# A change to a kernel

A Trainium2 kernel in raw Bass. Each change is traced through the code before it is run; then its result is given, and at the end why.

## The inputs

From the reference program:

~~~python
kernel_name = 'mk_conv_preact_d2_conv_nchw256_7aa2aa'
~~~

The reference program's inputs, by name, type and shape:

~~~text
x: float32 [8, 256, 128, 128]
L0_conv_w_embed: float32 [256, 256, 4, 4]
L0_conv_b_embed: float32 [256]
L0_conv_cpb_w1: float32 [512, 2]
L0_conv_cpb_b1: float32 [512]
L0_conv_cpb_w2: float32 [8, 512]
L0_conv_w_qkv: float32 [768, 256]
L0_conv_b_qkv: float32 [768]
L0_conv_w_proj: float32 [256, 256]
L0_conv_b_proj: float32 [256]
L0_conv_w_unembed: float32 [256, 256, 4, 4]
L0_conv_b_unembed: float32 [256]
L1_conv_w1: float32 [64, 256]
L1_conv_w2: float32 [256, 64]
~~~

## The kernel

This version passes the check below. Parts that the changes do not touch are left out, as marked.

~~~python
import concourse.bass as bass
from concourse import mybir
from contextlib import ExitStack
B, C, H, W = 8, 256, 128, 128
PT = 4
HP, WP_ = H // PT, W // PT
N = HP * WP_
NH_, HD = 8, 32
HID = C // 4
CPB = 512
REL = 2 * HP - 1
UB = (2 * HP - PT) * WP_
GN_EPS = 1e-5
def build(nc, a, plane_sums):
# ... lines 15 to 19 left out
    d_wu = nc.dram_tensor("split_unembed", [2, 4, 2, 128, 2, 2, 2, 128], f32, kind="Internal").ap()
    d_tab = nc.dram_tensor("bias_table", [2, NH_, REL * REL], f32, kind="Internal").ap()
# ... lines 22 to 26 left out
    with ctx:
        def region(*layouts):
            seen, most = {}, 0
            for layout in layouts:
                with ExitStack() as piece:
                    size = 0
                    for name, shape, dt in layout:
                        seen[name] = piece.enter_context(nc.sbuf_tensor(name, shape, dt))
                        k = 2 if dt == bf16 else 4
                        for s in shape[1:]:
                            k *= s
                        size += (k + 31) // 32 * 32
                    most = max(most, size)
            ctx.enter_context(nc.sbuf_tensor("hold_" + layouts[0][0][0], [128, most // 4], f32))
            return seen
        r = region(
# ... lines 43 to 46 left out
            [("raw", [128, 2, UB], f32), ("raw_h", [128, 2, UB], f32r), ("raw_l", [128, 2, UB], f32r),
             ("rel", [3, REL * REL], f32), ("hid", [128, 2, 512], f32), ("tab", [NH_, REL * REL], f32),
             ("tab_rev", [NH_, REL * REL], f32), ("cpb1", [3, CPB], f32), ("cpb2", [128, 4, NH_], f32),
             ("raw_m", [128, 2, UB], bf16), ("ident0", [128, 128], f32)])
        x1, bias_t, q_stack, k_stack = r["x1"], r["bias_t"], r["q_stack"], r["k_stack"]
        qk, qk_h, qk_l = r["qk"], r["qk_h"], r["qk_l"]
        pro = r
# ... lines 54 to 75 stand in the diff
        cos_h = sb("cos_h", [128, 32])
        bn = sb("bn", [128, 32, 6])
        neg_max = sb("neg_max", [16, 128], f32r)
        mx = sb("mx", [128, 2, 16])
        vec = sb("vec", [128, 64])
        b_embed, b_un, b_proj, b_v = (vec[:, 2 * i:2 * i + 2] for i in range(4))
# ... lines 82 to 86 left out
        spec = vec[:, 32:40].rearrange("p (o f) -> p o f", f=4)
# ... lines 88 to 91 left out
        mean, gneg = vec[:, 60:62], vec[:, 62:64]
        PS = [ctx.enter_context(nc.psum_tensor(f"wide{i}", [128, 1024], f32)) for i in range(3)]
        PB = [ctx.enter_context(nc.psum_tensor(f"bank{i}", [128, 512], f32)) for i in range(2)]
        small = PS[2]
        def sem(name):
            return ctx.enter_context(nc.semaphore(name))
        s = {}
# ... lines 99 to 111 stand in the diff
        block = ctx.enter_context(nc.Block())
        def positive(count):
            return not isinstance(count, int) or count > 0
        def max_tiles(step):
            return min(16, 2 * (step + 1) if step < 4 else step + 5)
# ... lines 117 to 135 left out
        def _(sp):
            def const(dst, src):
                sp.dma_start(dst, src).then_inc(s["const_in"], 16)
# ... lines 139 to 152 left out
            def raw_load(n):
                sl = n % 2
# ... lines 155 to 159 left out
                if n < 16:
                    w = a["w_embed"] if n < 8 else a["w_unembed"]
                    ch, p = divmod(n % 8, 4)
# ... lines 163 to 167 left out
                for i in range(4):
                    src = bass.AP(d_tab.tensor, ((1 - t) * NH_ + h) * REL * REL + i * REL,
# ... lines 170 to 172 left out
            def raw_store(n):
                sl = n % 2
# ... lines 175 to 178 left out
                hl = (pro["raw_h"][:, sl, :].bitcast(f32), pro["raw_l"][:, sl, :].bitcast(f32))
                ch, p = divmod(n % 8, 4)
                for t in range(2):
# ... lines 182 to 184 left out
                    elif n < 16:
                        src = hl[t][:, 0:1024].rearrange("c (q o k) -> c q o k", o=2, k=128)
# ... lines 187 to 190 left out
                    elif n < RAW_LOW:
                        sp.dma_start(d_bt[n - 16, :, t, :], hl[t]).then_inc(inc, 16)
                    elif t == 0:
                        sp.dma_start(d_mt[n - RAW_LOW], pro["raw_m"][:, sl, :]).then_inc(inc, 16)
# ... lines 195 to 204 left out
            for sl in range(2):
                sp.wait_ge(s[f"raw_out{sl}"], raw_out_total(sl, RAW))
            def load_stats(b, k):
                if k >= 2:
                    sp.wait_ge(s["chunk_done"], 16 * b + k - 1)
# ... lines 210 to 212 left out
                ch, kk = divmod(k, 8)
                src = x[b, ch * 128:ch * 128 + 128, kk * 16:kk * 16 + 16, :]
                sp.dma_start(dst.rearrange("c (h w) -> c h w", w=W), src).then_inc(inc, 16)
            def load_embed_x(b, k):
                if k >= 2:
                    sp.wait_ge(s["split_done"], 32 * b + 2 * (k - 2) + 2)
                else:
                    sp.wait_ge(s["chunk_done"], 16 * b + 15 + k)
                dst, inc = xs[:, k % 2, :], s[f"xs_in{k % 2}"]
                (ch, p), nh = divmod(k // 2, 4), k % 2
                src = xv[b, ch * 128:ch * 128 + 128, nh * 16:nh * 16 + 16, p, :]
                sp.dma_start(dst.rearrange("c (h w) -> c h w", w=W), src).then_inc(inc, 16)
            def load_embed_w(b, w):
                i, qp = divmod(w, 2)
# ... lines 227 to 249 stand in the diff
                        load_embed_w(b, 0)
                        load_embed_w(b, 1)
                    if k < 14:
                        load_embed_w(b, k + 2)
                        load_embed_w(b, k + 3)
                load_embed_x(b, k)
            def load_max_t(b, h):
                if h >= 2:
                    sp.wait_ge(s["max_done"], 64 * b + 8 * (h - 1))
                sp.dma_start(max_t[h % 2][:, :], d_mt[h]).then_inc(s[f"maxt_in{h % 2}"], 16)
            def load_bias(b, j):
                if j >= 2:
                    sp.wait_ge(s["score_mm"], 64 * b + 16 * (j - 1))
                for hd in range(2):
                    sp.dma_start(bias_t[:, j % 2, hd, :, :].bitcast(f32), d_bt[2 * j + hd]).then_inc(s[f"bias_in{j % 2}"], 16)
            def attention(b, nxt):
                sp.wait_ge(s["split_used"], 32 * b + 32)
                sp.dma_start(w_qkv[:, :, :], a["w_qkvt"].rearrange("(k p) o -> p k o", p=128)).then_inc(s["wqkv_in"], 16)
                sp.dma_start(w_proj[:, :, :], a["w_projt"].rearrange("(k p) o -> p k o", p=128)).then_inc(s["wqkv_in"], 16)
                if positive(128 * b):
                    sp.wait_ge(s["out_done"], 128 * b)
# ... lines 271 to 277 left out
                        for j in range(4):
                            sp.dma_start(stack[32 * t:32 * t + 32, 4 * (i % 2) + j, :].bitcast(f32),
                                         parts[t][32 * j:32 * j + 32, i, :].bitcast(f32)).then_inc(s["stack_in"], 16)
                sp.wait_ge(s["stack_in"], 768 * b + 768)
# ... lines 282 to 290 stand in the diff
                    if j in (1, 2):
                        load_bias(b, j + 1)
# ... lines 293 to 300 stand in the diff
                        load_un_w(b, 2)
                        load_un_w(b, 3)
                        sp.wait_ge(s["prob_used"], 64 * b + 64)
                        sp.wait_ge(s["max_done"], 64 * b + 64)
                    elif i >= 2:
                        load_un_w(b, 2 * i)
                        load_un_w(b, 2 * i + 1)
                    oh, p = divmod(i, 4)
                    sp.dma_start(x1r[:, oh, p], xv[b, oh * 128:oh * 128 + 128, :, p, :]).then_inc(s[f"xr_in{i}"], 16)
            def store(b, j):
                sp.wait_ge(s["final_done"], 8 * b + j + 1)
                oh, qt = divmod(j, 4)
# ... lines 313 to 322 stand in the diff
                embed(0, k)
            def batch(b, nxt):
                attention(b, nxt)
                unembed(b)
# ... lines 327 to 335 stand in the diff
        @block.gpsimd
        def _(pool):
            nc.gpsimd.memset(power, -0.5).then_inc(s["power_done"], 1)
            pool.wait_ge(s["power_done"], 1)
            def attention(b, nxt):
                pool.wait_ge(s["split_used"], 32 * b + 32)
# ... lines 342 to 344 left out
                if positive(128 * b):
                    pool.wait_ge(s["out_done"], 128 * b)
# ... lines 347 to 350 left out
            def rstd_x(b):
                pool.wait_ge(s["veps_done"], b + 1)
                nc.gpsimd.tensor_tensor(rstd, veps, power, ALU.pow).then_inc(s["rstd_done"], 1)
            def tail(b):
                pool.wait_ge(s["veps1_done"], b + 1)
                nc.gpsimd.tensor_tensor(rstd1, veps, power, ALU.pow).then_inc(s["rstd1_done"], 1)
                pool.wait_ge(s["gate_done"], b + 1)
                pool.nop().then_inc(s["passed"], 1)
                for j in range(8):
                    oh, qt = divmod(j, 4)
                    part = x1[:, oh, 4096 * qt:4096 * qt + 4096]
                    nc.gpsimd.tensor_scalar(part, part, scale1[:, oh:oh + 1], shift1[:, oh:oh + 1],
                                            ALU.mult, ALU.add).then_inc(s["final_done"], 1)
# ... lines 364 to 369 left out
        def _(act):
            act.wait_ge(s["const_in"], 16 * 13)
            nc.scalar.activation(ident[:, :], pro["ident0"][:, :], ACT.Identity).then_inc(s["ident_done"], 1)
            nc.scalar.activation(b_qks[:, 0:2], b_qk[:, 0:2], ACT.Identity, scale=SCALE).then_inc(s["ident_done"], 1)
            nc.scalar.activation(b_qks[:, 2:4], b_qk[:, 2:4], ACT.Identity).then_inc(s["ident_done"], 1)
            for n in range(RAW):
                sl = n % 2
                act.wait_ge(s[f"raw_in{sl}"], raw_in_total(n))
                if n >= 2:
                    act.wait_ge(s[f"raw_out{sl}"], raw_out_total(sl, n - 1))
                w = raw_width(n)
                dst = (pro["raw_h"] if n < RAW_LOW else pro["raw_m"])[:, sl, 0:w]
                nc.scalar.activation(dst, raw_part(n), ACT.Identity).then_inc(s["raw_h_done"], 1)
                if n < 16:
                    for i in range(2):
# ... lines 385 to 389 left out
                        nc.scalar.activation(pro["hid"][:, m % 2, 0:nb], PB[m % 2][:, 0:nb], ACT.Relu)\
                            .then_inc(s["hid_done"], 1)
            def normalise(b, k):
                sl, ch = k % 2, k // 8
                if k == 0:
                    act.wait_ge(s["coef_done"], b + 1)
# ... lines 396 to 401 stand in the diff
                    nc.scalar.activation(z[:, oh, :], PS[oh][:, :], ACT.Identity, bias=b_embed[:, oh:oh + 1])\
                        .then_inc(s["z_done"], 1)
                if positive(128 * b):
                    act.wait_ge(s["out_done"], 128 * b)
                for i in range(4):
                    act.wait_ge(s["qk_mm"], 4 * b + i + 1)
                    nc.scalar.activation(qk[:, i, :], PS[i % 2][:, :], ACT.Identity, bias=b_qks[:, i:i + 1],
                                         scale=SCALE if i < 2 else 1.0).then_inc(s["qk_done"], 1)
                for i in range(2):
                    act.wait_ge(s["v_mm"], 2 * b + i + 1)
# ... lines 412 to 447 stand in the diff
                    nc.scalar.activation(hidden, small[0:HID, 16:20], ACT.Relu).then_inc(s["hid1_done"], 1)
                else:
# ... lines 450 to 468 stand in the diff
            for k in range(16):
                normalise(0, k)
            def batch(b, nxt):
                attention(b)
                after(b, nxt)
            batches(act, batch)
        @block.vector
        def _(dve):
            def link(ins, name, value):
                ins.then_inc(s[name], 1)
                dve.wait_ge(s[name], value)
            dve.wait_ge(s["const_in"], 16 * 13)
            for n in range(RAW_LOW):
                sl = n % 2
                dve.wait_ge(s["raw_h_done"], n + 1)
                if n >= 2:
                    dve.wait_ge(s[f"raw_out{sl}"], raw_out_total(sl, n - 1))
                w = raw_width(n)
                nc.vector.tensor_tensor(pro["raw_l"][:, sl, 0:w], raw_part(n),
                                        pro["raw_h"][:, sl, 0:w].bitcast(f32), ALU.subtract).then_inc(s["raw_l_done"], 1)
# ... lines 489 to 498 left out
            nc.vector.tensor_tensor(b_proj, small[:, 0:2], b_proj, ALU.add).then_inc(s["prep"], 1)
            def stats_sum(b, k):
                sl, ch = k % 2, k // 8
                dve.wait_ge(s[f"xs_in{sl}"], 16 * (16 * b + k // 2 + 1))
                for i in range(4):
                    ins = nc.vector.bn_stats(bn[:, 4 * (k % 8) + i, :], xs[:, sl, 512 * i:512 * i + 512])
                ins.then_inc(s["chunk_done"], 1)
                if k % 8 == 7:
                    dve.wait_ge(s["chunk_done"], 16 * b + k + 1)
                    dve.nop().then_inc(s["passed"], 1)
                    link(nc.vector.bn_aggr(mv[:, ch, :], bn[:, :, :].rearrange("p n t -> p (n t)")),
                         "stat_done", 2 * b + ch + 1)
# ... lines 511 to 523 left out
                nc.vector.scalar_tensor_tensor(shift, mean, -1.0, rstd, ALU.mult, ALU.mult).then_inc(s["coef_done"], 1)
            def split(b, e):
                k, qp = divmod(e, 2)
                sl, hs = k % 2, e % 2
                src = xs[:, sl, :].rearrange("c (t q) -> c q t", q=PT)[:, 2 * qp:2 * qp + 2, :]
# ... lines 529 to 538 left out
            def attention(b, nxt):
# ... lines 540 to 544 left out
                def maximum(j, t):
# ... lines 546 to 550 left out
                    if positive(64 * b + 16 * j + t):
                        dve.wait_ge(s["max_done"], 64 * b + 16 * j + t)
                        dve.nop().then_inc(s["passed"], 1)
                    nc.vector.tensor_tensor_reduce(
                        out=dump[:, :], in0=PS[2][:, :], in1=max_t[h % 2][:, off:off + N], scale=1.0, scalar=-3.0e38,
                        op0=ALU.add, op1=ALU.max, accum_out=mx[:, j % 2, t:t + 1]).then_inc(s["max_done"], 1)
                def negate(j):
                    dve.wait_ge(s["tr_mm"], 4 * b + j + 1)
                    if positive(16 * (4 * b + j)):
                        dve.wait_ge(s["nmax_in"], 16 * (4 * b + j))
                    nc.vector.tensor_scalar(neg_max[:, :], PS[2][0:16, 0:128], -1.0, None, ALU.mult)\
                        .then_inc(s["nmax_done"], 1)
                def normalise(j, nh):
                    dve.wait_ge(s["prob_used"], 64 * b + 16 * j + 8 * nh + 8)
# ... lines 565 to 567 left out
                    for hd in range(2):
                        h = 2 * j + hd
                        ins = nc.vector.tensor_tensor(
                            z[32 * (h % 4):32 * (h % 4) + 32, h // 4, 512 * nh:512 * nh + 512],
                            PB[nh][64 * hd:64 * hd + 32, :], rows[64 * hd + 32:64 * hd + 64, :], ALU.mult)
                    ins.then_inc(s["o_done"], 1)
# ... lines 574 to 576 left out
                for j in range(4):
                    done = 0
                    for step in range(16):
                        if j < 3:
                            want = max_tiles(step)
                            while done < want:
                                maximum(j + 1, done)
                                done += 1
                        if step == 2 and j > 0:
                            normalise(j - 1, 1)
                        if step == 10:
# ... lines 588 to 595 stand in the diff
                for oh in range(2):
                    dve.wait_ge(s["z2h_done"], 2 * b + oh + 1)
                    nc.vector.scalar_tensor_tensor(z2[:, 1, oh, :], PS[oh][:, :], b_proj[:, oh:oh + 1],
                                                   z2[:, 0, oh, :].bitcast(f32), ALU.add, ALU.subtract)\
                        .then_inc(s["z2_done"], 1)
            def unembed(b):
                for g in range(32):
                    oh, p, q = g // 16, g // 4 % 4, g % 4
                    if q == 0:
                        dve.wait_ge(s[f"xr_in{g // 4}"], 16 * (b + 1))
                    dve.wait_ge(s["un_mm"], 32 * b + g + 1)
# ... lines 607 to 612 stand in the diff
                            ins = nc.vector.bn_stats(bn[:, 8 * p + i, :], x1r[:, oh, p, 4 * i:4 * i + 4, :])
                        ins.then_inc(s["bn_done"], 1)
                        dve.wait_ge(s["bn_done"], 8 * b + g // 4 + 1)
                        dve.nop().then_inc(s["passed"], 1)
                        if p == 3:
                            link(nc.vector.bn_aggr(mv[:, oh, :], bn[:, :, :].rearrange("p n t -> p (n t)")),
                                 "mv1_done", 2 * b + oh + 1)
            def gate_part(b, step):
# ... lines 621 to 623 left out
                elif step == 1:
                    group_var(b, "gv1_mm", "veps1_done", 6)
                elif step == 2:
                    dve.wait_ge(s["sums_in"], 16 * 32 * (b + 1))
                    dve.wait_ge(s["rstd1_done"], b + 1)
                    for n in range(8):
                        oh, f = divmod(n, 4)
# ... lines 631 to 640 stand in the diff
                elif step == 3:
                    dve.wait_ge(s["y2_mm"], b + 1)
                    link(nc.vector.tensor_reduce(gsum, small[:, 24:32].rearrange("p (o f) -> p o f", f=4), AX.X, ALU.add),
                         "gate_link", 5 * b + 1)
                    nc.vector.tensor_scalar(gneg, gsum, -0.25, 80.0, ALU.mult, ALU.min).then_inc(s["spec_done"], 1)
                else:
                    dve.wait_ge(s["gexp_done"], b + 1)
                    link(nc.vector.tensor_scalar(gexp, gexp, 1.0, None, ALU.add), "gate_link", 5 * b + 2)
                    link(nc.vector.reciprocal(gate, gexp), "gate_link", 5 * b + 3)
                    link(nc.vector.tensor_tensor(gr, gate, rstd1, ALU.mult), "gate_link", 5 * b + 4)
                    link(nc.vector.tensor_scalar(scale1, gr, 1.0, None, ALU.add), "gate_link", 5 * b + 5)
                    nc.vector.scalar_tensor_tensor(shift1, mean, -1.0, gr, ALU.mult, ALU.mult).then_inc(s["gate_done"], 1)
            def after(b, nxt):
                for k in range(16):
# ... lines 655 to 661 stand in the diff
            coefficients(0)
            for e in range(32):
                split(0, e)
            def batch(b, nxt):
                attention(b, nxt)
# ... lines 667 to 670 left out
        def _(pe):
# ... lines 672 to 674 left out
            for n in range(16):
                for i in range(2):
# ... lines 677 to 681 left out
                    nc.tensor.matmul(PB[m % 2][:, 0:nb], pro["cpb1"][:, 128 * kt:128 * kt + 128],
                                     pro["rel"][:, 512 * cb:512 * cb + nb], start=True, stop=True).then_inc(s["hid_mm"], 1)
# ... lines 684 to 689 left out
            for oh in range(2):
                for ch in range(2):
                    ins = nc.tensor.matmul(small[:, oh:oh + 1], w_proj[:, ch, 128 * oh:128 * oh + 128], b_v[:, ch:ch + 1],
                                           start=ch == 0, stop=ch == 1)
            ins.then_inc(s["bp_mm"], 1)
            def tiny(after_, value, rhs, col, done):
                pe.wait_ge(s[after_], value)
                nc.tensor.matmul(small[:, col:col + 2], group[:, :], rhs, start=True, stop=True).then_inc(s[done], 1)
            def embed_sub(b, e):
                k, qp = divmod(e, 2)
# ... lines 700 to 707 left out
                wr = w_ring[:, w % 4, :].rearrange("c (t q o) -> c t q o", t=2, o=C)
                for q in range(2):
                    for oh in range(2):
                        for t, (wt, xt) in enumerate(((0, 0), (0, 1), (1, 0))):
                            ins = nc.tensor.matmul(PS[oh][:, 512 * nh:512 * nh + 512], wr[:, wt, q, 128 * oh:128 * oh + 128],
# ... lines 713 to 716 left out
            def attention(b, nxt):
                pe.wait_ge(s["z_done"], 2 * b + 2)
                pe.wait_ge(s["wqkv_in"], 32 * b + 48)
                for i in range(4):
# ... lines 721 to 723 left out
                    for nh in range(2):
                        for ch in range(2):
                            ins = nc.tensor.matmul(PS[i % 2][:, 512 * nh:512 * nh + 512], w_qkv[:, ch, col:col + 128],
                                                   z[:, ch, 512 * nh:512 * nh + 512], start=ch == 0, stop=ch == 1)
                    ins.then_inc(s["qk_mm"], 1)
                for i in range(2):
                    pe.wait_ge(s["qk_done"], 4 * b + 3 + i)
                    for t in range(4):
                        mt = 4 * i + t
                        for ch in range(2):
                            ins = nc.tensor.matmul(PS[i][:, 256 * t:256 * t + 256], z[:, ch, 128 * mt:128 * mt + 128],
                                                   w_qkv[:, ch, 512:768], start=ch == 0 , stop=ch == 1)
                    ins.then_inc(s["v_mm"], 1)
                def score_max(j, t):
# ... lines 738 to 741 left out
                    for mh in range(2):
                        ins = nc.tensor.matmul(PS[2][:, 512 * mh:512 * mh + 512], q_stack[0:96, h, 128 * nt:128 * nt + 128],
# ... lines 744 to 747 left out
                    nc.tensor.transpose(PS[2][0:16, 0:128], mx[:, j % 2, :], ident[:, :].bitcast(f32)).then_inc(s["tr_mm"], 1)
                def scores(j, step):
# ... lines 750 to 753 left out
                    else:
                        pe.wait_ge(s["v_done"], 2 * b + 2)
                    off = (HP - 4 - 4 * mt) * WP_ + 512 * nh
                    for hd in range(2):
                        h = 2 * j + hd
                        at = PS[n % 2][:, 512 * hd:512 * hd + 512]
                        nc.tensor.matmul(at, k_stack[0:97, h, 128 * mt:128 * mt + 128],
                                         q_stack[0:97, h, 512 * nh:512 * nh + 512], start=True, stop=False)
                        for t in range(2):
                            ins = nc.tensor.matmul(at, ident[:, :], bias_t[:, j % 2, hd, t, off:off + 512],
                                                   start=False, stop=t == 1)
                    ins.then_inc(s["score_mm"], 1)
                def values(j, step):
                    nh, mt = divmod(step, 8)
                    n = 16 * j + step
                    pe.wait_ge(s["exp_done"], 64 * b + n + 1)
                    if mt == 0 and n >= 16:
                        pe.wait_ge(s["o_done"], 8 * b + 2 * (j - 1) + nh + 1)
                    for hd in range(2):
                        ins = nc.tensor.matmul(PB[nh][64 * hd:64 * hd + 64, :], v[:, mt, 2 * j + hd, :],
                                               prob[:, n % 2, 512 * hd:512 * hd + 512], start=mt == 0, stop=mt == 7)
                    ins.then_inc(s["prob_used"], 1)
# ... lines 776 to 781 left out
                for j in range(4):
                    pe.wait_ge(s[f"bias_in{j % 2}"], 32 * (2 * b + j // 2 + 1))
                    pe.wait_ge(s["nmax_in"], 16 * (4 * b + j + 1))
                    done = 0
                    for step in range(16):
                        scores(j, step)
                        if j < 3:
# ... lines 789 to 794 stand in the diff
                        if step or j:
# ... lines 796 to 801 stand in the diff
                    tiny("stat_done", 2 * b + 4, mv[:, :, 0], 0, "gm_mm")
                    tiny("dev_done", 4 * b + 8, var, 2, "gv_mm")
                pe.wait_ge(s["o_done"], 8 * b + 8)
                for oh in range(2):
                    for nh in range(2):
                        for ch in range(2):
                            ins = nc.tensor.matmul(PS[oh][:, 512 * nh:512 * nh + 512], w_proj[:, ch, 128 * oh:128 * oh + 128],
                                                   z[:, ch, 512 * nh:512 * nh + 512], start=ch == 0, stop=ch == 1)
                    ins.then_inc(s["proj_mm"], 1)
# ... lines 811 to 817 stand in the diff
                    pe.wait_ge(s["x1_done"], 32 * b + g - 1)
                pe.wait_ge(s[f"w_in{sl}"], 16 * (8 * b + 4 + w // 4 + 1))
                wr = w_ring[:, sl, :].rearrange("c (t k q o) -> c t k q o", t=2, k=2, q=2)
                for nh in range(2):
                    for ch in range(2):
                        for t, (wt, zt) in enumerate(((0, 0), (0, 1), (1, 0))):
                            ins = nc.tensor.matmul(PS[g % 2][:, 512 * nh:512 * nh + 512], wr[:, wt, ch, q % 2, :],
                                                   z2[:, zt, ch, 512 * nh:512 * nh + 512],
# ... lines 826 to 841 stand in the diff
                elif step == 1:
# ... lines 843 to 849 stand in the diff
                else:
                    pe.wait_ge(s["hid1_done"], b + 1)
                    for oh in range(2):
                        ins = nc.tensor.matmul(small[:, 24 + 4 * oh:28 + 4 * oh], mlp2[:, 128 * oh:128 * oh + 128], hidden,
# ... lines 854 to 871 stand in the diff
            tiny("dev_done", 4, var, 2, "gv_mm")
            for e in range(32):
                embed_sub(0, e)
            def batch(b, nxt):
                attention(b, nxt)
                after(b, nxt)
            batches(pe, batch)
def kernel(**inputs):
# ... lines 880 to 889 left out
    g = {k: np.asarray(v) for k, v in inputs.items()}
    c = np.ascontiguousarray
    def columns(vec):
        return c(vec.reshape(-1, 128).T)
    ah, aw = dct_rows(H), dct_rows(W)
# ... lines 895 to 900 stand in the diff
        "w_embed": c(g["L0_conv_w_embed"].transpose(1, 2, 3, 0)).reshape(C, PT, PT * C),
        "w_unembed": c(g["L0_conv_w_unembed"].transpose(0, 2, 3, 1)).reshape(C, PT, PT * C),
        "w_qkvt": c(g["L0_conv_w_qkv"].T), "w_projt": c(g["L0_conv_w_proj"].T),
        "b_embed": columns(g["L0_conv_b_embed"]), "b_unembed": columns(g["L0_conv_b_unembed"]),
        "b_proj": columns(g["L0_conv_b_proj"]), "b_v": columns(g["L0_conv_b_qkv"][2 * C:]),
        "b_qk": columns(g["L0_conv_b_qkv"][:2 * C]),
        "cpb_w1t": c(g["L0_conv_cpb_w1"].T), "cpb_b1": g["L0_conv_cpb_b1"].reshape(1, CPB),
        "cpb_w2t": c(g["L0_conv_cpb_w2"].T),
# ... lines 909 to 915 stand in the diff
    aps = {k: nc.dram_tensor("in_" + k, v.shape, mybir.dt.from_np(v.dtype), kind="ExternalInput").ap()
           for k, v in arrays.items()}
    aps["out"] = nc.dram_tensor("x_out", (B, C, H, W), mybir.dt.float32, kind="ExternalOutput").ap()
    build(nc, aps, sums)
    res = run_bass_kernel_spmd(nc, [{"in_" + k: v for k, v in arrays.items()}], core_ids=[0])
    return res.results[0]["x_out"]
~~~

## The check

Each version is built for the chip and then run in the instruction-level simulator with its race detector on. The run must end, and the outputs must be finite and agree with the reference within bounds. A version can fail by a data race, a semaphore race, a deadlock, NaN or inf, wrong values, a read of memory that it has not written, or a refusal by the build. The simulator fills memory that was never written with NaN and refuses most reads of bytes that still belong to an earlier tile. The race detector takes semaphore waits and drains, with what follows from them, as order. Queue order serves between TensorE's matmuls and transposes, except in the row-tile case below; on another engine it does not order a compute instruction's write after an earlier compute instruction's read, whatever the distance. It also counts as data races, when nothing orders them, two engines on one PSUM bank and 32-partition quadrant, reads included; two matmuls from different row tiles of one tiling mode into one bank and quadrant; and two Pool instructions in which different Q7 cores both read or both write the same 16 partitions, the cores being counted from each operand's start partition. A wait on an engine's compute instruction covers its earlier compute instructions. Most reads of SBUF or PSUM bytes last written under another tensor's name are refused, padding included.

## Change 1, to the kernel above

~~~diff
--- before.py
+++ after.py
@@ -54,22 +54,25 @@
         x1v = x1[:, :, :].rearrange("c o (hp p wp q) -> c o p q hp wp", p=PT, wp=WP_, q=PT)
         x1r = x1[:, :, :].rearrange("c o (hp p w) -> c o p hp w", p=PT, w=W)
         xs = region([("x_stream", [128, 2, 2048], f32)])["x_stream"]
-        r = region([("x1_rows", [128, 2, 8, W], f32)], [("mlp1", [128, 2, HID], f32), ("mlp2", [HID, C], f32)])
-        x1t, mlp1, mlp2 = r["x1_rows"], r["mlp1"], r["mlp2"]
+        r = region([("x_rows", [128, 2, 8, W], f32)],
+                   [("basis", [128, 8, 4 * PT * PT], f32), ("mlp1", [128, 2, HID], f32), ("mlp2", [HID, C], f32),
+                    ("zf", [128, 2, 2, 4 * PT * PT], f32r)])
+        x_rows, basis, mlp1, mlp2, zf = r["x_rows"], r["basis"], r["mlp1"], r["mlp2"], r["zf"]
         r = region([("x_split", [128, 2, 2, 2, 512], f32r)],
                    [("prob", [128, 2, 1024], f32), ("v", [128, 8, NH_, 2 * HD], f32)],
                    [("pad", [128, 2048], f32), ("z2", [128, 2, 2, N], f32r)])
         x_split, prob, v, z2 = r["x_split"], r["prob"], r["v"], r["z2"]
         r = region([("w_ring", [128, 4, 1024], f32r)],
-                   [("w_qkv", [128, 2, 3 * C], f32), ("w_proj", [128, 2, C], f32), ("max_t1", [128, UB], bf16)])
-        w_ring, w_qkv, w_proj = r["w_ring"], r["w_qkv"], r["w_proj"]
+                   [("w_qkv", [128, 2, 3 * C], f32), ("dump", [128, N], bf16), ("max_t1", [128, UB], bf16),
+                    ("w_proj", [128, 2, C], f32), ("unit_rows", [128, 512], f32)])
+        w_ring, w_qkv, w_proj, dump, unit_rows = r["w_ring"], r["w_qkv"], r["w_proj"], r["dump"], r["unit_rows"]
         max_t = [pro["max_t0"], r["max_t1"]]
-        z = region([("z", [128, 2, N], f32)])["z"]
-        rows = region([("rows", [128, 512], f32)])["rows"]
-        r = region([("row_sums", [128, 2, 2, W], f32)], [("dump", [128, N], bf16)])
-        row_sums, dump = r["row_sums"], r["dump"]
+        r = region([("z", [128, 2, N], f32)], [("z2t", [128, 8, C], f32)])
+        z, z2t = r["z"], r["z2t"]
         def sb(name, shape, dt=f32):
             return ctx.enter_context(nc.sbuf_tensor(name, shape, dt))
+        rows = sb("rows", [128, 512])
+        row_sums = sb("row_sums", [128, 2, 2, W])
         ident = sb("ident", [128, 128], f32r)
         group = sb("group", [128, 128])
         cos_w = sb("cos_w", [128, 2, W])
@@ -99,13 +102,13 @@
         for name in (
             "const_in raw_in0 raw_in1 raw_out0 raw_out1 tab_out xs_in0 xs_in1 w_in0 w_in1 w_in2 w_in3 "
             "wqkv_in stack_in bias_in0 bias_in1 maxt_in0 maxt_in1 nmax_in "
-            "xr_in0 xr_in1 xr_in2 xr_in3 xr_in4 xr_in5 xr_in6 xr_in7 rows_in sums_in mlp_in out_done "
+            "xr_in0 xr_in1 xr_in2 xr_in3 xr_in4 xr_in5 xr_in6 xr_in7 rows_in0 rows_in1 sums_in gate_in out_done "
             "ident_done raw_h_done raw_l_done hid_mm hid_done tab_mm tab_done rev_done bp_mm prep "
-            "split_used qk_mm v_mm smax_mm tr_mm score_mm prob_used proj_mm un_mm rows_mm "
+            "split_used qk_mm v_mm smax_mm tr_mm score_mm prob_used proj_mm un_mm rows_mm z2t_mm zf_mm wu_used "
             "gm_mm gv_mm gm1_mm gv1_mm y1_mm y2_mm "
-            "norm_done z_done qk_done v_done exp_done z2h_done rows_done hid1_done gexp_done "
+            "norm_done z_done qk_done v_done exp_done z2h_done rows_done z2t_done zfh_done hid1_done gexp_done "
             "h_done split_done qkh_done qks_done max_done nmax_done recip_done o_done z2_done x1_done bn_done "
-            "chunk_done stat_done dev_done veps_done coef_done mv1_done dev1_done veps1_done spec_link spec_done gate_link gate_done "
+            "chunk_done stat_done dev_done veps_done coef_done mv1_done dev1_done veps1_done spec_link spec_done zf_done gate_link gate_done "
             "ones_done kone_done power_done rstd_done rstd1_done final_done passed"
         ).split():
             s[name] = sem(name)
@@ -227,23 +230,35 @@
                 if w >= 4:
                     sp.wait_ge(s["split_used"], 32 * b + 4 * (i - 2) + 3 + qp)
                 elif not first(b):
-                    last = 12 + (w + 1) % 4
-                    sp.wait_ge(s["un_mm"], 32 * (b - 1) + 2 * last + 2)
+                    sp.wait_ge(s["wu_used"], 32 * (b - 1) + 2 * (12 + w) + 2)
                 else:
                     sp.wait_ge(s["bp_mm"], 1)
                 sp.dma_start(w_ring[:, w % 4, :].bitcast(f32), d_we[i, qp].rearrange("c t w -> c (t w)"))\
                     .then_inc(s[f"w_in{w % 4}"], 16)
             def load_un_w(b, w):
                 if w >= 4:
-                    sp.wait_ge(s["un_mm"], 32 * b + 2 * (w - 4) + 2)
-                elif w in (1, 2):
+                    sp.wait_ge(s["wu_used"], 32 * b + 2 * (w - 4) + 2)
+                elif w == 0:
+                    sp.wait_ge(s["v_mm"], 2 * b + 2)
+                elif w == 1:
+                    sp.wait_ge(s["max_done"], 64 * b + 64)
+                elif w == 2:
                     sp.wait_ge(s["proj_mm"], 2 * b + 2)
-                elif w == 3:
-                    sp.wait_ge(s["max_done"], 64 * b + 64)
+                else:
+                    sp.wait_ge(s["sums_in"], 16 * (32 * b + 32))
                 (oh, p), qp = divmod(w // 2, 4), w % 2
-                sl = (w + 3) % 4
-                sp.dma_start(w_ring[:, sl, :].bitcast(f32), d_wu[oh, p, qp].rearrange("c t k q o -> c (t k q o)"))\
-                    .then_inc(s[f"w_in{sl}"], 16)
+                sp.dma_start(w_ring[:, w % 4, :].bitcast(f32), d_wu[oh, p, qp].rearrange("c t k q o -> c (t k q o)"))\
+                    .then_inc(s[f"w_in{w % 4}"], 16)
+            def load_unit(b, n):
+                if n == 0:
+                    if positive(b):
+                        sp.wait_ge(s["y2_mm"], b)
+                for j in range(2):
+                    if n > 0:
+                        sp.wait_ge(s["rows_mm"], 32 * b + 2 * n + j - 1)
+                    c0 = 16 * n + 8 * j
+                    sp.dma_start(x_rows[:, j, :, :], x[b, c0:c0 + 8, :, :].rearrange("c h w -> h c w"))\
+                        .then_inc(s[f"rows_in{j}"], 16)
             def embed(b, k):
                 if k % 2 == 0:
                     if k == 0:
@@ -282,9 +297,7 @@
                 load_bias(b, 0)
                 load_bias(b, 1)
                 for j in range(4):
-                    sp.wait_ge(s["nmax_done"], 4 * b + j + 1)
-                    sp.dma_start(q_stack[96:97, 2 * j:2 * j + 2, :].bitcast(f32),
-                                 neg_max[:, :].bitcast(f32)).then_inc(s["nmax_in"], 16)
+                    load_unit(b, 4 * j)
                     if j < 3:
                         load_max_t(b, 2 * j + 2)
                         load_max_t(b, 2 * j + 3)
@@ -293,8 +306,15 @@
                     if nxt:
                         for k in range(4 * j, 4 * j + 4):
                             load_stats(b + 1, k)
+                    if j == 3:
+                        load_un_w(b, 0)
+                    for n in range(4 * j + 1, 4 * j + 4):
+                        load_unit(b, n)
             def unembed(b):
-                load_un_w(b, 0)
+                sp.wait_ge(s["rows_mm"], 32 * b + 32)
+                sp.dma_start(basis[:, :, :], a["basis"]).then_inc(s["gate_in"], 16)
+                sp.dma_start(mlp1[:, :, :], a["w1t"].rearrange("(k p) o -> p k o", p=128)).then_inc(s["gate_in"], 16)
+                sp.dma_start(mlp2[:, :], a["w2t"]).then_inc(s["gate_in"], 16)
                 for i in range(8):
                     if i == 0:
                         load_un_w(b, 1)
@@ -313,10 +333,6 @@
                 sp.dma_start(out[b, oh * 128:oh * 128 + 128, 32 * qt:32 * qt + 32, :],
                              x1[:, oh, 4096 * qt:4096 * qt + 4096].rearrange("c (h w) -> c h w", w=W))\
                     .then_inc(s["out_done"], 16)
-            def mlp_weights(b):
-                sp.wait_ge(s["rows_mm"], 16 * b + 16)
-                sp.dma_start(mlp1[:, :, :], a["w1t"].rearrange("(k p) o -> p k o", p=128)).then_inc(s["mlp_in"], 16)
-                sp.dma_start(mlp2[:, :], a["w2t"]).then_inc(s["mlp_in"], 16)
             for k in range(16):
                 load_stats(0, k)
             for k in range(16):
@@ -327,9 +343,9 @@
                 for k in range(16):
                     if nxt:
                         embed(b + 1, k)
-                    if k == 10:
-                        mlp_weights(b)
-                for j in range(8):
+                    if k >= 11:
+                        store(b, k - 11)
+                for j in range(5, 8):
                     store(b, j)
             batches(sp, batch)
             sp.wait_ge(s["out_done"], 128 * B)
@@ -396,6 +412,10 @@
                 act.wait_ge(s[f"xs_in{sl}"], 16 * (16 * b + 8 + k // 2 + 1))
                 nc.scalar.activation(xs[:, sl, :], xs[:, sl, :], ACT.Identity, bias=shift[:, ch:ch + 1],
                                      scale=rstd[:, ch:ch + 1]).then_inc(s["norm_done"], 1)
+            def move_max(b, j):
+                act.wait_ge(s["nmax_done"], 4 * b + j + 1)
+                act.dma_start(q_stack[96:97, 2 * j:2 * j + 2, :].bitcast(f32),
+                              neg_max[:, :].bitcast(f32)).then_inc(s["nmax_in"], 16)
             def attention(b):
                 for oh in range(2):
                     act.wait_ge(s["split_used"], 32 * b + 32)
@@ -412,36 +432,41 @@
                     nc.scalar.activation(v[:, 4 * i:4 * i + 4, :, 0:HD],
                                          PS[i][:, :].rearrange("p (t h d) -> p t h d", t=4, d=HD), ACT.Identity)\
                         .then_inc(s["v_done"], 1)
+                move_max(b, 0)
                 for n in range(64):
                     act.wait_ge(s["score_mm"], 64 * b + n + 1)
                     if n >= 2:
                         act.wait_ge(s["prob_used"], 64 * b + n - 1)
                     nc.scalar.activation(prob[:, n % 2, :], PS[n % 2][:, :], ACT.Exp).then_inc(s["exp_done"], 1)
+                    if n % 16 == 13 and n < 48:
+                        move_max(b, n // 16 + 1)
+                    if n % 16 >= 12:
+                        unit_out(b, 4 * (n // 16) + n % 16 - 12)
                 for oh in range(2):
                     act.wait_ge(s["proj_mm"], 2 * b + oh + 1)
                     nc.scalar.activation(z2[:, 0, oh, :], PS[oh][:, :], ACT.Identity, bias=b_proj[:, oh:oh + 1])\
                         .then_inc(s["z2h_done"], 1)
-            def load_rows(b, n):
-                oh, cu = divmod(n, 8)
-                act.wait_ge(s["x1_done"], 32 * b + 16 * (oh + 1))
-                if n == 0:
-                    if positive(b):
-                        act.wait_ge(s["y2_mm"], b)
-                for k in range(16):
-                    c = cu + 8 * k
-                    act.dma_start(x1t[:, k // 8, k % 8, :], x1[c:c + 1, oh, :].rearrange("c (h w) -> c h w", w=W))\
-                        .then_inc(s["rows_in"], 16)
-            def unit(b, n):
-                act.wait_ge(s["rows_mm"], 16 * b + n + 1)
-                if n + 1 < 16 and n != 7:
-                    load_rows(b, n + 1)
-                if positive(16 * (32 * b + 2 * n)):
+            def unit_out(b, n):
+                act.wait_ge(s["rows_mm"], 2 * (16 * b + n) + 2)
+                if n > 0:
                     act.wait_ge(s["sums_in"], 16 * (32 * b + 2 * n))
-                nc.scalar.activation(rows[:, :], PB[n % 2][:, :], ACT.Identity).then_inc(s["rows_done"], 1)
+                elif positive(b):
+                    act.wait_ge(s["spec_done"], 2 * b)
+                nc.scalar.activation(unit_rows[:, :], PS[2][:, 512:1024], ACT.Identity).then_inc(s["rows_done"], 1)
                 act.wait_ge(s["rows_done"], 16 * b + n + 1)
-                oh, cu = divmod(n, 8)
+                oh, cu = divmod(16 * n, 128)
                 for u in range(2):
-                    act.dma_start(row_sums[cu:cu + 121:8, oh, u, :], rows[u:u + 97:32, :]).then_inc(s["sums_in"], 16)
+                    act.dma_start(row_sums[cu:cu + 16, oh, u, :], unit_rows[u:u + 97:32, :]).then_inc(s["sums_in"], 16)
+            def z2_turned(b):
+                for i, src in enumerate((PS[2][:, :], PB[0][:, :], PB[1][:, :])):
+                    act.wait_ge(s["z2t_mm"], 3 * b + i + 1)
+                    t0 = (0, 4, 6)[i]
+                    t1 = (4, 6, 8)[i]
+                    nc.scalar.activation(z2t[:, t0:t1, :].rearrange("p t k -> p (t k)"), src, ACT.Identity)\
+                        .then_inc(s["z2t_done"], 1)
+                act.wait_ge(s["zf_mm"], b + 1)
+                nc.scalar.activation(zf[:, 0, :, :].rearrange("p k f -> p (k f)"), PB[1][:, 0:128], ACT.Identity)\
+                    .then_inc(s["zfh_done"], 1)
             def gate_steps(b, step):
                 if step == 0:
                     act.wait_ge(s["y1_mm"], b + 1)
@@ -450,19 +475,13 @@
                     act.wait_ge(s["spec_done"], 2 * b + 2)
                     nc.scalar.activation(gexp, gneg, ACT.Exp).then_inc(s["gexp_done"], 1)
             def after(b, nxt):
-                load_rows(b, 0)
-                for n in range(8):
-                    unit(b, n)
+                z2_turned(b)
                 for k in range(16):
                     if nxt:
                         normalise(b + 1, k)
-                    if k == 1:
-                        load_rows(b, 8)
-                    if 2 <= k < 10:
-                        unit(b, k + 6)
-                    if k == 13:
+                    if k == 5:
                         gate_steps(b, 0)
-                    if k == 15:
+                    if k == 8:
                         gate_steps(b, 1)
             act.wait_ge(s["ident_done"], 3)
             act.wait_ge(s["prep"], 1)
@@ -588,8 +607,8 @@
                             normalise(j, 0)
                         if j < 3 and step == 13:
                             negate(j + 1)
-                        if nxt and step % 4 == 3:
-                            stats_sum(b + 1, 4 * j + step // 4)
+                        if nxt and step in (2, 5, 8, 11):
+                            stats_sum(b + 1, 4 * j + step // 3)
                 normalise(3, 1)
                 if nxt:
                     coefficients(b + 1)
@@ -607,6 +626,11 @@
                     at = x1v[:, oh, p, q]
                     nc.vector.scalar_tensor_tensor(at, PS[g % 2][:, :].rearrange("c (h w) -> c h w", w=WP_),
                                                    b_un[:, oh:oh + 1], at, ALU.add, ALU.add).then_inc(s["x1_done"], 1)
+                    if g == 1:
+                        dve.wait_ge(s["zfh_done"], b + 1)
+                        nc.vector.tensor_tensor(zf[:, 1, :, :].rearrange("p k f -> p (k f)"), PB[1][:, 0:128],
+                                                zf[:, 0, :, :].rearrange("p k f -> p (k f)").bitcast(f32),
+                                                ALU.subtract).then_inc(s["zf_done"], 1)
                     if q == 3:
                         dve.wait_ge(s["x1_done"], 32 * b + g + 1)
                         for i in range(8):
@@ -631,10 +655,14 @@
                         u, vv = divmod(f, 2)
                         link(nc.vector.tensor_tensor_reduce(
                             out=rows[:, 0:W], in0=row_sums[:, oh, u, :], in1=cos_w[:, vv, :], scale=1.0, scalar=0.0,
-                            op0=ALU.mult, op1=ALU.add, accum_out=spec[:, oh, f:f + 1]), "spec_link", 12 * b + n + 1)
+                            op0=ALU.mult, op1=ALU.add, accum_out=spec[:, oh, f:f + 1]), "spec_link", 14 * b + n + 1)
+                    dve.wait_ge(s["wu_used"], 32 * b + 32)
+                    spec_all = vec[:, 32:40]
+                    link(nc.vector.tensor_tensor(spec_all, PB[0][:, 0:8], spec_all, ALU.add), "spec_link", 14 * b + 9)
+                    link(nc.vector.tensor_tensor(gneg, b_un, mean, ALU.subtract), "spec_link", 14 * b + 10)
                     for f in range(4):
-                        link(nc.vector.scalar_tensor_tensor(spec[:, :, f], mean, -plane_sums[f], spec[:, :, f],
-                                                            ALU.mult, ALU.add), "spec_link", 12 * b + 9 + f)
+                        link(nc.vector.scalar_tensor_tensor(spec[:, :, f], gneg, plane_sums[f], spec[:, :, f],
+                                                            ALU.mult, ALU.add), "spec_link", 14 * b + 11 + f)
                     for oh in range(2):
                         ins = nc.vector.tensor_scalar(spec[:, oh, :], spec[:, oh, :], rstd1[:, oh:oh + 1], None, ALU.mult)
                     ins.then_inc(s["spec_done"], 1)
@@ -655,7 +683,7 @@
                     if nxt:
                         split(b + 1, 2 * k)
                         split(b + 1, 2 * k + 1)
-                    for step in {1: (0,), 3: (1,), 11: (2,), 15: (3, 4)}.get(k, ()):
+                    for step in {1: (0,), 3: (1,), 5: (2,), 7: (3,), 9: (4,)}.get(k, ()):
                         gate_part(b, step)
             for k in range(16):
                 stats_sum(0, k)
@@ -789,6 +817,8 @@
                             want = max_tiles(step)
                             if done == 0:
                                 pe.wait_ge(s["nmax_done"], 4 * b + j + 1)
+                            if done == 0 and j > 0:
+                                pe.wait_ge(s["rows_done"], 16 * b + 4 * j)
                             while done < want:
                                 score_max(j + 1, done)
                                 done += 1
@@ -796,6 +826,8 @@
                             values(*divmod(16 * j + step - 1, 16))
                         if j < 3 and step == 13:
                             transpose_max(j + 1)
+                        if step >= 12:
+                            unit(b, 4 * j + step - 12)
                 values(3, 15)
                 if nxt:
                     pe.wait_ge(s["nmax_done"], 4 * b + 4)
@@ -811,7 +843,7 @@
             def un_group(b, g):
                 oh, p, q = g // 16, g // 4 % 4, g % 4
                 w = 2 * (g // 4) + q // 2
-                sl = (w + 3) % 4
+                sl = w % 4
                 if g < 2:
                     pe.wait_ge(s["z2_done"], 2 * b + 2)
                 else:
@@ -826,16 +858,51 @@
                                                    start=ch == 0 and t == 0, stop=ch == 1 and t == 2)
                 ins.then_inc(s["un_mm"], 1)
             def unit(b, n):
-                pe.wait_ge(s["rows_in"], 256 * (16 * b + n + 1))
-                if n >= 2:
-                    pe.wait_ge(s["rows_done"], 16 * b + n - 1)
+                if n > 0:
+                    pe.wait_ge(s["rows_done"], 16 * b + n)
+                if n < 12:
+                    pe.wait_ge(s["max_done"], 64 * b + 16 * (n // 4) + 32)
                 for j in range(2):
+                    pe.wait_ge(s[f"rows_in{j}"], 16 * (16 * b + n + 1))
                     for i in range(2):
                         t = 2 * j + i
-                        ins = nc.tensor.matmul(PB[n % 2][32 * t:32 * t + 32, :], cos_h[:, :],
-                                               x1t[:, j, 4 * i:4 * i + 4, :].rearrange("h c w -> h (c w)"),
+                        ins = nc.tensor.matmul(PS[2][32 * t:32 * t + 32, 512:1024], cos_h[:, :],
+                                               x_rows[:, j, 4 * i:4 * i + 4, :].rearrange("h c w -> h (c w)"),
                                                start=True, stop=True)
-                ins.then_inc(s["rows_mm"], 1)
+                    ins.then_inc(s["rows_mm"], 1)
+            def turn_z2(b):
+                pe.wait_ge(s["z2_done"], 2 * b + 2)
+                pe.wait_ge(s["rows_done"], 16 * b + 16)
+                for t in range(8):
+                    at = PS[2][:, C * t:C * t + C] if t < 4 else PB[(t - 4) // 2][:, C * (t % 2):C * (t % 2) + C]
+                    for ch in range(2):
+                        for hl in range(2):
+                            ins = nc.tensor.matmul(at[:, 128 * ch:128 * ch + 128], z2[:, hl, ch, 128 * t:128 * t + 128],
+                                                   ident[:, :], start=hl == 0, stop=hl == 1)
+                    if t in (3, 5, 7):
+                        ins.then_inc(s["z2t_mm"], 1)
+            def z2_sums(b):
+                pe.wait_ge(s["z2t_done"], 3 * b + 3)
+                pe.wait_ge(s["gate_in"], 48 * b + 48)
+                for ch in range(2):
+                    for t in range(8):
+                        ins = nc.tensor.matmul(PB[1][:, 64 * ch:64 * ch + 64], z2t[:, t, 128 * ch:128 * ch + 128],
+                                               basis[:, t, :], start=t == 0, stop=t == 7)
+                ins.then_inc(s["zf_mm"], 1)
+            def y_sums(b, g):
+                oh, p, q = g // 16, g // 4 % 4, g % 4
+                sl = g // 2 % 4
+                if g == 0:
+                    pe.wait_ge(s["zf_done"], b + 1)
+                wr = w_ring[:, sl, :].rearrange("c (t k q o) -> c t k q o", t=2, k=2, q=2)
+                at = PB[0][:, 4 * oh:4 * oh + 4]
+                f = 4 * (g % 16)
+                for ch in range(2):
+                    for t, (wt, zt) in enumerate(((0, 0), (0, 1), (1, 0))):
+                        ins = nc.tensor.matmul(at, wr[:, wt, ch, q % 2, :], zf[:, zt, ch, f:f + 4],
+                                               start=g % 16 == 0 and ch == 0 and t == 0,
+                                               stop=g % 16 == 15 and ch == 1 and t == 2)
+                ins.then_inc(s["wu_used"], 1)
             def gate_mm(b, step):
                 if step == 0:
                     tiny("mv1_done", 2 * b + 2, mv[:, :, 0], 4, "gm1_mm")
@@ -843,7 +910,6 @@
                     tiny("dev1_done", 4 * b + 4, var, 6, "gv1_mm")
                 elif step == 2:
                     pe.wait_ge(s["spec_done"], 2 * b + 1)
-                    pe.wait_ge(s["mlp_in"], 32 * b + 32)
                     for ch in range(2):
                         ins = nc.tensor.matmul(small[0:HID, 16:20], mlp1[:, ch, :], spec[:, ch, :], start=ch == 0, stop=ch == 1)
                     ins.then_inc(s["y1_mm"], 1)
@@ -854,18 +920,20 @@
                                                start=True, stop=True)
                     ins.then_inc(s["y2_mm"], 1)
             def after(b, nxt):
+                turn_z2(b)
                 for g in range(32):
                     un_group(b, g)
-                    if g >= 18 and g % 2 == 0 and (g - 18) // 2 < 7:
-                        unit(b, (g - 18) // 2)
-                unit(b, 7)
+                    if g == 1:
+                        z2_sums(b)
+                    if g >= 4:
+                        y_sums(b, g - 4)
+                for g in range(28, 32):
+                    y_sums(b, g)
                 for k in range(16):
                     if nxt:
                         embed_sub(b + 1, 2 * k)
                         embed_sub(b + 1, 2 * k + 1)
-                    if 1 <= k < 9:
-                        unit(b, k + 7)
-                    for step in {0: (0,), 2: (1,), 12: (2,), 14: (3,)}.get(k, ()):
+                    for step in {0: (0,), 2: (1,), 4: (2,), 6: (3,)}.get(k, ()):
                         gate_mm(b, step)
             pe.wait_ge(s["prep"], 1)
             tiny("stat_done", 2, mv[:, :, 0], 0, "gm_mm")
@@ -895,6 +963,7 @@
     cos_h = np.zeros((H, 32), np.float32)
     cos_h[:, 0:2] = ah.T
     r = (np.arange(REL, dtype=np.float32) - np.float32(HP - 1)) / np.float32(HP - 1)
+    grid = np.einsum("uhp,vwq->hwpquv", ah.reshape(2, HP, PT), aw.reshape(2, WP_, PT)).reshape(8, 128, 4 * PT * PT)
     rel = np.stack([np.repeat(r, REL), np.tile(r, REL), np.ones(REL * REL, np.float32)])
     arrays = {
         "x": g["x"],
@@ -909,7 +978,7 @@
         "w1t": c(g["L1_conv_w1"].T), "w2t": c(g["L1_conv_w2"].T),
         "identity": np.eye(128, dtype=np.float32),
         "group_mean": np.kron(np.eye(16, dtype=np.float32), np.full((8, 8), 0.125, np.float32)),
-        "cos_h": cos_h, "cos_w": c(np.broadcast_to(aw[None], (128, 2, W))), "rel": rel,
+        "basis": c(grid.transpose(1, 0, 2)), "cos_h": cos_h, "cos_w": c(np.broadcast_to(aw[None], (128, 2, W))), "rel": rel,
     }
     sums = [float(ah[u].astype(np.float64).sum() * aw[w].astype(np.float64).sum()) for u in range(2) for w in range(2)]
     nc = bacc.Bacc("TRN2", target_bir_lowering=False, num_devices=1)
~~~

### Trace

1. Hunks in order.
- Buffers: `x_rows` shares a region with `basis`, `mlp1`, `mlp2`, `zf`. `dump`, `w_proj` and `unit_rows` now sit in the `w_ring` region, and `z2t` shares with `z`. `rows` and `row_sums` stand alone.
- Semaphores: `rows_in0/1`, `gate_in`, `z2t_mm`, `zf_mm`, `wu_used`, `z2t_done`, `zfh_done`, `zf_done`.
- SP: ring waits use `wu_used`, slot is `w % 4`, `load_unit` streams x, gate constants load in `unembed`, stores start at k=11.
- ACT: `move_max`, `unit_out`, `z2_turned`; gate steps at k=5 and 8.
- DVE: stats at steps 2, 5, 8, 11; `zf` low part at g=1; spectrum adds `PB[0]`; gates at k=1, 3, 5, 7, 9.
- PE: `unit` in bank 5 of `PS[2]`, `turn_z2`, `z2_sums`, `y_sums`. Host: `basis`.

2. Ring bytes. `w_qkv` 0..6144, `dump` ..8192, `max_t1` (1920 bf16, 3840 B) ..12032, `w_proj` ..14080, `unit_rows` ..16128, inside 16384. Slots are 4096 B. Slot 0 holds only `w_qkv`, and its load waits `v_mm` 2b+2. Slot 1 holds the `w_qkv` tail and `dump`, wait `max_done` 64b+64. Slot 2 holds `max_t1` and 256 B of `w_proj`, wait `proj_mm` after SP already passed `max_done`. Slot 3 holds `w_proj` and `unit_rows`, wait `sums_in` 16*(32b+32), the last reads of `unit_rows`. Each is covered. No region grows: `x_rows` 8192 B against 2048+512+1024+1024=4608, and `z2t` 8192 equals `z`.

3. Can `unit_rows` or `dump` meet embed weights of the same batch? ACT passes `split_used` 32b+32 at the top of attention; DVE reaches `dump` only after score matmuls that follow the embed. Both come later than the last ring read.

4. Ring refill. w=4 waits `wu_used` 32b+2, meaning `y_sums` 0 and 1, issued after un_groups 4 and 5. w=5 needs 4, so un_group 7, which waits `x1_done` 6, groups 0..5, needing `xr_in0` and `xr_in1`, issued at i=0 and i=1. In general w=2i+1 needs `y_sums` 4i-5 after un_group 4i-1, whose groups need `xr_in(i-1)`. For i=7 that is group 27 and `xr_in6`. No cycle. Next batch's embed w waits 2*(12+w)+2, the last use of slot w. Counts `16 * (8 * b + 4 + w // 4 + 1)` fit four embed and four unembed loads per slot.

5. Streaming x. `load_unit` n, half j waits `rows_mm` 32b+2n+j-1: n=1 waits 1 and 2, n=15 waits 29 and 30, so the same half was read. `rows_in{j}` has one DMA outstanding; PE waits 16*(16b+n+1). At n=0 with b>0 the wait is `y2_mm` b, after every `basis`, `zf` and `mlp` read. The gate constants wait `rows_mm` 32b+32.

6. Bank 5 of `PS[2]`. Unit n<12 waits `max_done` 64b+16*(n//4)+32: for n=0, 32; for n=8, 64. `max_tiles(11)` is 16, so all those tiles were issued by step 11. Does DVE reach them without waiting on the unit? Step 10 needs `prob_used` 16j+8, step 8 needs a stats chunk that SP loads before units 4j+1..; yes. ACT reads after `rows_mm` 2(16b+n)+2 and the next unit waits `rows_done`. The next group's `score_max` waits `rows_done` 16b+4j. The step-13 transpose and `tiny` write bank 4, so they do not collide with ACT's read of bank 5.

7. ACT blocking. At n=13 `move_max` waits `nmax_done`, from DVE step 13 after `tr_mm`. PE transposes in step 13 before unit 4j+1, and `values` there needs only `exp_done` of step 12, already issued. SP's stats loads do not wait on ACT's step 13. Unit 4j+3 needs `unit_out` at n%16=14. This drains. The row-96 DMA write to `q_stack` follows `out_done` on ACT and, through `nmax_done`, the SP stack copies.

8. Row sums layout. Rows u, u+32, u+64, u+96 hold 4 channels each, channel 16n+4t+c', and 4x512 equals 16x128 in `row_sums[cu:cu+16]`. At n=0 of the next batch `spec_done` 2b follows DVE's reads. `sums_in` reaches 512 per batch, two DMAs at a time, each pair awaited whole.

9. `turn_z2` waits `z2_done` and `rows_done` 16b+16. Is bank 4 still read by `coefficients(b + 1)`? That precedes `z2_done` in DVE's program, so the wait covers it. `PB` was read by `normalise(3, 1)`, covered by `o_done`. Groups in one bank finish before the next start, so the cleared bits (the Trainium skill's PSUM page: a first matmul clears the whole bank's bits on the quadrants it writes) harm none. ACT reads `PS[2]`, `PB[0]`, `PB[1]` at 3b+1, +2, +3, while PE has moved to other banks. `z2t` overwrites `z` only after `proj_mm`.

10. `z2_sums` waits `z2t_done` 3b+3 and `gate_in` 48b+48, and writes `PB[1]`. ACT writes `zf[:, 0]`, DVE at g=1 waits `zfh_done`, reads `PB[1]`, signals `zf_done`; `y_sums(0)` comes at g=4 and waits it. un_groups 0 and 1 need w=0 and no DVE result beyond `z2_done`, so `z2_sums` is reachable.

11. `y_sums` holds a group open in `PB[0]` over 16 g, with other matmuls only in `PS[0]`, `PS[1]`. oh=1 starts after oh=0 ended. DVE reads at `wu_used` 32b+32. Next writer is `values` of the next batch, after `y2_mm`, hence after `spec_done`.

12. Arithmetic. `basis` is token-major with f=(p,q,u,v); `f = 4 * (g % 16)` and g%16=4p+q match. x1 is x plus unembed plus `b_un`, so (b_un-mean)*plane_sums added to both sums is the same spectrum. Links: 8+1+1+4=14 per batch, values 14b+1..14b+14.

13. Gate order with nxt. PE k=4 waits `spec_done` from DVE k=5; splits 10 and 11 need embed_subs 8 and 9, done at k=4 ahead of the gate. ACT k=5 normalises first, then waits `y1_mm`. PE k=6 waits `hid1_done`; DVE k=7 needs subs 12 and 13, done. ACT k=8 waits `spec_done` 2b+2, whose xs load needs split 13 only, and SP's w 11 needs sub 15, at PE k=7, fed by DVE's split 15 before its gate. DVE k=9 waits `gexp_done`. SP's store at k=11 waits Pool after `gate_done`. No cycle. `gneg` is rewritten after `gexp_done` of the previous batch.

14. Hidden lines (`score_max`, `group_var`) are not judged. No fault was found. The riskiest new access is PE overwriting all of `PS[2]` and `PB` in `turn_z2`, closed by `pe.wait_ge(s["z2_done"], 2 * b + 2)` with the `rows_done` wait. The forecast is a pass.

Verdict before the run: it passes the check (chance of passing: 83 in 100).

### Result

The version passed the check.

## Why change 1 passed

A near version deadlocked:

~~~text
DeadlockException: Deadlock detected!
simulate(): machine quiescent with 12 timeline(s) still parked — deadlock:
  Core 0: DVE waits for ACT, ACT waits for SP, SP waits for PL, PL waits for DVE.
  The program has branches, so an instruction said to be still to come may never run.
  Core 0: DVE is stuck at I-4616 (EventSemaphore, just before kernel.py:552): norm_done (Sem161) is 25 and must be >= 26. ACT I-2425 (Activation, kernel.py:411) would add 1, but ACT is stuck at it; 22 more instructions would add to it.
[cut]
~~~

From that version to this one:

~~~diff
--- before.py
+++ after.py
@@ -344,6 +344,8 @@
                     if nxt:
                         embed(b + 1, k)
-                    if k >= 8:
-                        store(b, k - 8)
+                    if k >= 11:
+                        store(b, k - 11)
+                for j in range(5, 8):
+                    store(b, j)
             batches(sp, batch)
             sp.wait_ge(s["out_done"], 128 * B)
~~~

The place most likely to break is SP's program order between the next batch's x loads and this batch's stores.

DVE runs `split(b + 1, 2 * k)` before `gate_part`, and the last gate step stands at `9: (4,)`. At k=9 its first split needs chunk 9 normalised: `norm_done` 16+10=26 for batch 1. ACT's normalise of chunk 9 needs the load that SP issues in `embed(b + 1, 9)`.

In the near version SP meets `store(b, 0)` at k=8, ahead of that load. The store waits `final_done` 8b+1, Pool waits `gate_done`, and DVE gives it only after the k=9 split. This is the printed cycle, DVE, ACT, SP, Pool, with `norm_done` at 25 and 26 wanted.

`if k >= 11:` puts the first store after loads 9, 10 and 11. Load 11 waits `split_done` for splits up to 19, which DVE issues at k=9 before its gate step. Weights 12 and 13, loaded at k=10, need embed subs up to 18 and 19, also k=9. So everything SP waits on before the store can finish without the store. The deciding rule comes from the code and the message: an engine stopped at a wait issues nothing behind it.

The trace in hindsight. Step 13 decided it, but only in part. It said "SP's store at k=11 waits Pool after gate_done. No cycle." That is true, yet it never counted the load of chunk 9 that DVE's k=9 split needs, nor loads 10 and 11 ahead of the store; that margin was the real risk.

Recounts agree: the ring ends at 16128 B, w=5 needs `wu_used` 4, `max_done` is 64 for n=8, w 11 needs 16 subs, and links number 14.

Step 14 left `score_max` and `group_var` open, and the splits' ring waits in step 13 rest on left-out lines. The result settles those for the simulator only, not for a chip.

To carry over. When blocking stores are interleaved with prefetch loads on one queue, list which load index the engine producing the store's data needs before that result, and check that the queue issues this load ahead of the store's wait.
